# A change to a kernel

A Trainium2 kernel in raw Bass for eight cores. Each change is traced through the code before it is run; then its result is given, and at the end why.

## The inputs

The reference program's inputs, by name, type and shape, before any split over the cores:

~~~text
L0_attn_x: float32 [2, 2048, 512]
L0_attn_wq: float32 [2048, 512]
L0_attn_wk: float32 [512, 512]
L0_attn_wv: float32 [512, 512]
L0_attn_wo: float32 [512, 2048]
L0_ffn_w_up_q: int32 [2048, 512]
L0_ffn_w_up_scale: float32 [2048, 8]
L0_ffn_b_up: float32 [2048]
L0_ffn_w_up_lora_a: float32 [512, 16]
L0_ffn_w_up_lora_b: float32 [16, 2048]
L0_ffn_w_down_q: int32 [512, 2048]
L0_ffn_w_down_scale: float32 [512, 32]
L0_ffn_b_down: float32 [512]
L0_ffn_w_down_lora_a: float32 [2048, 16]
L0_ffn_w_down_lora_b: float32 [16, 512]
~~~

## The kernel

This version passes the check below. Parts that the changes do not touch are left out, as marked.

~~~python
from contextlib import ExitStack
import numpy as np
import concourse.bass as bass
from concourse import mybir
F32 = mybir.dt.float32
F32R = mybir.dt.float32r
I32 = mybir.dt.int32
ALU = mybir.AluOpType
ACT = mybir.ActivationFunctionType
NCORES = 8
P = 128
BATCH, SEQ, D = 2, 2048, 512
QUARTERS = NCORES // BATCH
OWN = SEQ // QUARTERS
PRE = SEQ - OWN
CHUNKS, OWN_CHUNKS = SEQ // P, OWN // P
PRE_CHUNKS = CHUNKS - OWN_CHUNKS
H, HKV, DH = 16, 4, 128
GROUP = H // HKV
KT = D // P
HALF = DH // 2
HID, RANK, QBLOCK = 2048, 16, 64
HT = HID // P
LN_EPS = 1e-5
# ... lines 25 to 33 stand in the diff
AHEAD = 6
Q_RING, O_RING = 4, 8
PIECES = [("k", kt) for kt in range(KT)] + [("v", kt) for kt in range(KT)] + [("q", hh) for hh in range(Q_RING)]
PROLOGUE_PIECES = [("q", 4), ("q", 5), ("o", 0), ("q", 6), ("o", 1), ("q", 7)]
# ... lines 38 to 44 left out
FFN_FIRST = len(PIECES)
# ... lines 46 to 50 left out
FFN_PIECES = []
for _side, _m in STEPS:
    if _side == "down":
        FFN_PIECES.append(("down", _m))
    elif _m % 2 == 0:
        FFN_PIECES += [("up", _m), ("up", _m + 1)]
PIECES += FFN_PIECES
PIECE = {name: p for p, name in enumerate(PIECES)}
RING = O_RING + Q_RING
def slot_of(p):
    kind, i = PIECES[p]
    if p >= FFN_FIRST:
        return FFN_SLOTS[(p - FFN_FIRST) % RING]
    if kind == "q":
        return i - Q_RING if i in (Q_RING, Q_RING + 1) else O_RING + i % Q_RING
    return {"k": i, "v": KT + i, "o": (i + 2) % O_RING}[kind]
FFN_SLOTS = [*range(O_RING, RING), *range(2, O_RING), 0, 1]
SLOT = [slot_of(p) for p in range(len(PIECES))]
# ... lines 69 to 74 stand in the diff
LORA_COLS = 2 * (D + HID)
LORA_ORDER = (0, 5, 9, 1, 6, 2, 7, 3, 8, 4)
LORA_LOADS = {4: (0, 1), 6: (2,), 7: (3,), 9: (4,), 10: (5,), 11: (6,), 13: (7,), 14: (8,)}
LORA_SPLITS = {5: (0,), 6: (1,), 8: (2,), 9: (3,), 10: (4,), 11: (5,), 13: (6,)}
LORA_LATE = {2: 7, 6: 8, 12: 9}
LORA_FIRST = 2 * W
POOL_TILES = 6
FIRST_UPS = 4
# ... lines 83 to 88 stand in the diff
H_RING = 4
TR_USES = [("x", 0)]
for _n in range(CHUNKS):
    TR_USES += [("x", _n + 1)] if _n + 1 < CHUNKS else []
    TR_USES += [("k", _n)] if _n >= PRE_CHUNKS else []
TR_USE = {name: u for u, name in enumerate(TR_USES)}
def rates():
    return np.exp2(np.float32(-8.0) * np.arange(1, H + 1, dtype=np.float32) / np.float32(H)).astype(np.float64)
def angles():
    inv = np.float32(1.0) / np.power(np.float32(10000.0), np.arange(0, DH, 2, dtype=np.float32) / np.float32(DH))
    return (np.arange(SEQ, dtype=np.float32)[:, None] * inv[None, :].astype(np.float32)).astype(np.float64)
def decay_tables():
    lam, r = rates(), np.arange(P, dtype=np.float64)
    far = PRE - 1 - np.arange(PRE, dtype=np.float64).reshape(PRE_CHUNKS, P)
# ... lines 103 to 110 left out
def first_live_heads():
    table = decay_tables()["c_k_decay"].reshape(P, CHUNKS - 1, HKV, GROUP)
    live = (table != 0.0).any(axis=0)
    assert not (live[:, :, :-1] & ~live[:, :, 1:]).any()
    return [[int(GROUP - live[n, g].sum()) for g in range(HKV)] for n in range(CHUNKS - 1)]
# ... lines 116 to 126 left out
    return sum(counts[kind](i) for kind, i in LN_STEPS[:LN_STEPS.index(step)])
# ... lines 128 to 139 left out
def program(nc, ctx, dram):
# ... lines 141 to 156 left out
    _, xt_own_r = area("xt_own", 2 * KT * OWN)
# ... lines 158 to 173 left out
    def w_full(p):
        return part(w_ring, (SLOT[p] * 2 + 1) * W, W)
# ... lines 176 to 195 left out
    ROTATED = 6144
# ... lines 197 to 199 left out
    vd = [split_tile(arena, arena_r, ROTATED + 5120 + u * 4 * W, 2 * W) for u in range(2)]
# ... lines 201 to 207 left out
    stage = [part(arena, i * W, W) for i in range(STAGES)]
# ... lines 209 to 222 left out
    w_loaded = [sem(f"w_loaded{i}") for i in range(RING)]
# ... lines 224 to 226 left out
    x_loaded = [sem(f"x_loaded{i}") for i in range(X_GROUPS)]
    ident_loaded, decays_loaded = sem("ident_loaded"), sem("decays_loaded")
    tok_tables_loaded = [sem(f"tok_tables_loaded{i}") for i in range(2)]
# ... lines 230 to 233 left out
    stage_loaded = [sem(f"stage_loaded{i}") for i in range(STAGES)]
    ln_chain, var_ready, std_ready, ln_ready = sem("ln_chain"), sem("var_ready"), sem("std_ready"), sem("ln_ready")
# ... lines 236 to 243 left out
    vd_ready, vd_hi_ready, vd_lo_ready = sem("vd_ready"), sem("vd_hi_ready"), sem("vd_lo_ready")
    sum_ready, sum_copied, sum_decayed = sem("sum_ready"), sem("sum_copied"), sem("sum_decayed")
# ... lines 246 to 255 left out
    stage_read_pool, stage_read = sem("stage_read_pool"), sem("stage_read")
# ... lines 257 to 262 left out
    def loads_until(p):
        return sum(16 if o < FFN_FIRST else 32 for o in range(p + 1) if SLOT[o] == SLOT[p])
    def multiplied(p):
        kind, i = PIECES[p]
        return {"k": (kproj_ready, CHUNKS), "v": (vproj_ready, CHUNKS), "q": (qproj_ready, i + 1),
# ... lines 268 to 274 stand in the diff
        else:
            eng.wait_ge(w_hi_ready, p + 1 - sum(o < p for o in HIGH_ON_DVE))
    def low_count(p, on_dve):
        return sum((o in LOW_ON_DVE) == on_dve for o in range(p + 1))
    def stage_used(eng, u):
        if u < POOL_TILES:
            eng.wait_ge(stage_read_pool, u + 1)
        else:
            eng.wait_ge(stage_read, u - POOL_TILES + 1)
    def lora_cols(col, count):
        first = LORA_ORDER.index(col // W) * W + col % W
        return slice(first, first + count)
    def lora_place(k):
        return lora[:, k * W:(k + 1) * W]
    def lora_needed(i):
        side, m = FFN_PIECES[i]
# ... lines 291 to 295 left out
        return max(LORA_ORDER.index(lhs // W), LORA_ORDER.index(rhs // W)) + 1
    def lora_rows(s):
        return slice(2 * RANK, STACK) if s * W < LORA_RHS["up"] else slice(0, RANK)
    def state_formed(eng, g, c):
        eng.wait_ge(sum_copied, c * HKV + HALF_ORDER.index(g) + 1)
# ... lines 301 to 304 left out
    def ln_group_of(n):
        return next(i for i, g in enumerate(LN_GROUPS) if n in g)
    def on_dve(i):
        return sum(j not in LN_ON_POOL for j in range(i + 1))
    def raw_x(n):
        return x_ring[n // 4 % 2][:, n % 4, :] if n < PRE_CHUNKS else x_own[:, n % OWN_CHUNKS, :]
    def normal_x(n):
        return x_ring[n // 4 % 2][:, n % 4, :] if n < CHUNKS else x1n[:, n % OWN_CHUNKS, :]
    def xt(n):
        if n < PRE_CHUNKS:
# ... lines 315 to 317 left out
    first_live = first_live_heads()
    starts_at = [next(n for n in range(CHUNKS - 1) if first_live[n][g] < GROUP) for g in range(HKV)]
    def live_col(n):
        if n >= PRE_CHUNKS:
            return 0
        return DH * next(g for g in range(HKV) if first_live[n][g] < GROUP)
    LATE_COLS = live_col(0)
    LATE_CHUNK = next(n for n in range(CHUNKS) if live_col(n) < LATE_COLS)
    def early(p):
        return slice(LATE_COLS if p < 2 * KT else 0, W)
# ... lines 328 to 335 stand in the diff
        assert starts_at[0] >= 3
        return bank_st[0] if n == 1 else bank_k
    def output_parts(c):
        return ((0, W),) if c < OWN_CHUNKS - 1 else ((0, W // 2), (W // 2, W))
    OUTPUTS = [(c, c0, c1) for c in range(OWN_CHUNKS) for c0, c1 in output_parts(c)]
    block = ctx.enter_context(nc.Block())
    @block.sync
    def _(sp):
        def load_piece(p):
            in_slot = [o for o in range(p) if SLOT[o] == SLOT[p]]
            if in_slot:
                sp.wait_ge(*multiplied(in_slot[-1]))
            if p < FFN_FIRST:
                cols = early(p)
                sp.dma_start(w_full(p)[:, cols], dram["w_attn"][p * P:(p + 1) * P, cols]).then_inc(w_loaded[SLOT[p]], 16)
            else:
                i = p - FFN_FIRST
                load_stage(i, dram["w_ffn"][i * P:(i + 1) * P, :], I32)
                for e in range(P // QBLOCK):
                    scales = dram["w_scale"][e:e + 1, i * W:(i + 1) * W].partition_broadcast(QBLOCK)
                    sp.dma_start(w_full(p)[e * QBLOCK:(e + 1) * QBLOCK, :], scales).then_inc(w_loaded[SLOT[p]], 16)
        def load_stage(u, source, dtype):
            if u >= STAGES:
                stage_used(sp, u - STAGES)
            elif u >= 2:
                sp.wait_ge(qd_ready, H if u == STAGES - 1 else H - GROUP)
            sp.dma_start(stage[u % STAGES][0:source.shape[0]].bitcast(dtype), source).then_inc(stage_loaded[u % STAGES], 16)
# ... lines 363 to 373 left out
        def load_q_decay(g):
            if g >= 2:
                sp.wait_ge(qd_ready, (g - 1) * GROUP)
            sp.dma_start(q_decay[g % 2].rearrange("p h i -> p (h i)"), dram["c_q_decay"][:, g * W:(g + 1) * W])\
              .then_inc(q_decay_loaded[g % 2], 16)
        def load_x(i):
            first, count = LN_GROUPS[i][0], len(LN_GROUPS[i])
            if 8 <= first < PRE_CHUNKS:
                sp.wait_ge(tr_ready, TR_USE["x", first - 7] + 1)
            rows = dram["x"][first * P:(first + count) * P, :].rearrange("(c p) d -> p c d", p=P)
            c = first % OWN_CHUNKS
# ... lines 385 to 391 stand in the diff
                  .then_inc(tok_tables_loaded[i], 16)
        load_x(0)
        sp.dma_start(ident, dram["c_ident"]).then_inc(ident_loaded, 16)
        for p in range(KT):
            load_piece(p)
# ... lines 397 to 404 stand in the diff
        load_x(3)
        load_tok_tables(1)
# ... lines 407 to 418 stand in the diff
        sp.dma_start(sin, dram["c_sin"]).then_inc(q_tables_loaded, 16)
        sp.wait_ge(tr_ready, TR_USE["x", CHUNKS - 1] + 1)
        for g in range(2):
# ... lines 422 to 425 left out
        for t in range(TASKS):
# ... lines 427 to 437 left out
            if t == 10:
                sp.wait_ge(q_scaled, H)
                sp.wait_ge(q_rotated, H)
                for i in range(STAGES):
                    load_piece(FFN_FIRST + i)
            if t == 13:
                for i in range(STAGES, FFN_AHEAD):
                    load_piece(FFN_FIRST + i)
        for i in range(FFN_AHEAD, len(FFN_PIECES)):
# ... lines 447 to 452 left out
        for i, (c, c0, c1) in enumerate(OUTPUTS):
            sp.wait_ge(out_ready, i + 1)
            sp.dma_start(dram["out"][c * P:(c + 1) * P, c0:c1], out_sb[c][:, c0:c1]).then_inc(out_stored, 16)
        sp.wait_ge(out_stored, 16 * len(OUTPUTS))
    @block.tensor
    def _(pe):
# ... lines 459 to 466 left out
        def transpose_k(n):
# ... lines 468 to 470 left out
            for g in range(HKV):
                mm = pe.transpose(bank_tr[u % 2][:, g * P:(g + 1) * P], k_tok[n % 2][2][:, g * DH:(g + 1) * DH], ident)
            mm.then_inc(tr_ready, 1)
        def project_by_token(out, n, first, kts=range(KT)):
            hi, lo = xt(n)
            c0 = live_col(n)
            for kt in kts:
# ... lines 478 to 481 left out
                mm = split_product(pe, out[:, c0:W], (hi[:, kt, :], lo[:, kt, :]), weight(first + kt, c0, W),
                                   kt == 0, kt == KT - 1)
# ... lines 484 to 489 left out
        def values(n):
            if 1 <= n <= PRE_CHUNKS:
                pe.wait_ge(v_copied, n)
# ... lines 493 to 510 stand in the diff
        def query(hh):
            p = PIECE["q", hh]
            weights_ready(pe, p)
# ... lines 514 to 521 left out
            for kt in range(KT):
                mm = split_product(pe, bank_q[hh][:, :], weight(p, kt * DH, (kt + 1) * DH),
                                   (xt_own_hi[:, kt, :], xt_own_lo[:, kt, :]), kt == 0, kt == KT - 1)
            mm.then_inc(qproj_ready, 1)
        def scores(t):
# ... lines 527 to 531 left out
            pe.wait_ge(q_lo_ready, (g + 1) * GROUP)
            cols = slice(c * P, (c + 1) * P)
            lhs = (kt_own_hi[:, g, cols], kt_own_lo[:, g, cols])
            s = q_slot(g * GROUP)
            q_hi, q_lo = (q_tile_r[:, s:s + GROUP, j, cols] for j in (0, 1))
            out = bank_sc[:, :].rearrange("p (h i) -> p h i", h=GROUP)
            split_product(pe, out, lhs, (q_hi, q_lo), True, True).then_inc(sc_ready, 1)
        def from_state(t):
            g, c = divmod(t, OWN_CHUNKS)
            pe.wait_ge(qd_ready, (g + 1) * GROUP)
# ... lines 542 to 548 left out
        def from_chunk(t):
# ... lines 550 to 557 left out
            pr_hi, pr_lo, _ = pr_tile[t % 2]
# ... lines 559 to 607 left out
        def up(m, first=0, last=OWN_CHUNKS):
# ... lines 609 to 618 left out
            cols = slice(first * P, last * P)
# ... lines 620 to 625 left out
        def down(m):
# ... lines 627 to 631 left out
            for c in range(OWN_CHUNKS):
                if m == 0 and c >= 2:
                    pe.wait_ge(h_ready, c + 1)
                h = tuple(a[:, c * P:(c + 1) * P] for a in h_tile[m % H_RING][:2])
# ... lines 636 to 641 left out
        def warm_up_clock(count):
            for _ in range(count):
# ... lines 644 to 649 left out
        project_by_token(bank_v, 0, KT, range(KT // 2))
        transpose_x(1)
        project_by_token(bank_v, 0, KT, range(KT // 2, KT)).then_inc(vproj_ready, 1)
# ... lines 653 to 663 stand in the diff
            if n + 1 < CHUNKS:
# ... lines 665 to 673 stand in the diff
            query(hh)
        scores(0)
        for t in range(TASKS):
# ... lines 677 to 692 left out
        o_project(TASKS - 1, 0, GROUP // 2)
        transpose_x1(1)
        lora_product(4)
        o_project(TASKS - 1, GROUP // 2, GROUP)
# ... lines 697 to 711 left out
    def _(dve):
        def statistics(i):
            group = LN_GROUPS[i]
            base = ln_chain_before(("statistics", i))
            if group[0] < CHUNKS:
                dve.wait_ge(x_loaded[i], 16)
            else:
                dve.wait_ge(y_added, group[-1] - CHUNKS + 1)
            for n in group:
                dve.bn_stats(ln_stats[:, n, :], raw_x(n)).then_inc(ln_chain, 1)
            dve.wait_ge(ln_chain, base + len(group))
            for n in group:
                dve.bn_aggr(ln_mv[:, n, :], ln_stats[:, n, :]).then_inc(ln_chain, 1)
            if i in LN_ON_POOL:
                return
            dve.wait_ge(ln_chain, base + 2 * len(group))
            cols = slice(group[0], group[-1] + 1)
            dve.tensor_scalar(ln_ve[:, cols], ln_mv[:, cols, 1], LN_EPS, None, ALU.add).then_inc(var_ready, 1)
        def norm_scale(i):
            group = LN_GROUPS[i]
            base = ln_chain_before(("scale", i))
            cols, count = slice(group[0], group[-1] + 1), len(group)
            dve.wait_ge(std_ready, on_dve(i))
            dve.wait_ge(var_ready, on_dve(i))
            dve.reciprocal(ln_r0[:, cols], ln_std[:, cols]).then_inc(ln_chain, 1)
            dve.wait_ge(ln_chain, base + 1)
            for n in group:
                r0 = ln_r0[:, n:n + 1]
                dve.tensor_scalar(ln_t1[:, n:n + 1], ln_ve[:, n:n + 1], r0, r0, ALU.mult, ALU.mult).then_inc(ln_chain, 1)
            dve.wait_ge(ln_chain, base + 1 + count)
            dve.tensor_scalar(ln_t0[:, cols], ln_t1[:, cols], -0.5, 1.5, ALU.mult, ALU.add).then_inc(ln_chain, 1)
            dve.wait_ge(ln_chain, base + 2 + count)
            for n in group:
                dve.tensor_scalar(ln_rstd[:, n:n + 1], ln_t0[:, n:n + 1], ln_r0[:, n:n + 1], None, ALU.mult)\
                   .then_inc(ln_chain, 1)
            dve.wait_ge(ln_chain, base + 2 + 2 * count)
            for n in group:
                ins = dve.tensor_scalar(ln_nmr[:, n:n + 1], ln_mv[:, n, 0:1], ln_rstd[:, n:n + 1], -1.0,
                                        ALU.mult, ALU.mult)
            ins.then_inc(ln_ready, 1)
        def high_weight(p):
            dve.wait_ge(w_loaded[SLOT[p]], loads_until(p))
            cols = early(p)
            dve.tensor_copy(w_hi(p)[:, cols], w_full(p)[:, cols]).then_inc(w_hi_dve, 1)
        def low_weight(p):
            high_part_made(dve, p)
            lo, full, hi = (t[:, early(p)] for t in (w_lo(p), w_full(p), w_hi(p)))
            dve.tensor_tensor(lo, full, hi.bitcast(F32), ALU.subtract).then_inc(w_lo_dve, 1)
        def low_of_transposed(name):
# ... lines 761 to 763 left out
            if kind == "x":
                hi, lo = xt(n)
            else:
                cols = slice(n % OWN_CHUNKS * P, (n % OWN_CHUNKS + 1) * P)
# ... lines 768 to 778 stand in the diff
                return ap[:, c0:W].rearrange("p (h a i) -> p h a i", h=heads, a=2)
            def table(t, *lead):
                ap = t[:, n, :]
                for _ in lead:
                    ap = ap.unsqueeze(1)
                return ap.to_broadcast([P, *lead, HALF])
            src, dst, other = halves(key_bank(n)[:, :]), halves(k_tok[n % 2][2]), halves(rot_b(n))
            dve.tensor_tensor(dst, src, table(cos_tok, heads, 2), ALU.mult)
            dve.scalar_tensor_tensor(other[:, :, 0, :], src[:, :, 1, :], -1.0, table(sin_tok, heads), ALU.mult, ALU.mult)
            dve.tensor_tensor(other[:, :, 1, :], src[:, :, 0, :], table(sin_tok, heads), ALU.mult).then_inc(k_rotated, 1)
        def low_keys(n):
            dve.wait_ge(k_hi_ready, n + 1)
            if n >= PRE_CHUNKS:
# ... lines 792 to 800 stand in the diff
            dve.wait_ge(v_hi_ready, OWN_CHUNKS)
            dve.tensor_tensor(v_own_lo[:, c, :], bank_v[:, :], v_own_hi[:, c, :].bitcast(F32), ALU.subtract)\
               .then_inc(v_lo_dve, 1)
        def decay_sums(c, u):
            if c == 0 and u == 0:
                dve.wait_ge(decays_loaded, 32)
            for g in HALVES[u]:
                dve.wait_ge(sum_copied, c * HKV + HALF_ORDER.index(g) + 1)
                s = bank_st[g][:, :].rearrange("p (h e) -> p h e", e=DH)
                dec = block_decay[:, g * GROUP:(g + 1) * GROUP].unsqueeze(2).to_broadcast([P, GROUP, DH])
                dve.tensor_tensor(s, s, dec, ALU.mult).then_inc(sum_decayed, 1)
        def scale_query(hh):
# ... lines 813 to 817 left out
            dve.tensor_tensor(q, q, cos, ALU.mult).then_inc(q_scaled, 1)
# ... lines 819 to 823 left out
        def low_query(hh):
            dve.wait_ge(q_hi_ready, hh + 1)
            hi, lo = q_tile_r[:, q_slot(hh), 0, :], q_tile_r[:, q_slot(hh), 1, :]
            dve.tensor_tensor(lo, bank_q[hh][:, :], hi.bitcast(F32), ALU.subtract).then_inc(q_lo_ready, 1)
        def decay_query(hh):
            g, h = divmod(hh, GROUP)
# ... lines 830 to 836 left out
            dve.tensor_tensor(qd, q, dec, ALU.mult).then_inc(qd_ready, 1)
        def mask_scores(t):
# ... lines 839 to 842 left out
            dve.tensor_tensor(bank_sc[:, :], bank_sc[:, :], mask[g % 2], ALU.mult).then_inc(masked, 1)
        def low_scores(t):
            dve.wait_ge(pr_hi_ready, t + 1)
            hi, lo, _ = pr_tile[t % 2]
            dve.tensor_tensor(lo, bank_sc[:, :], hi.bitcast(F32), ALU.subtract).then_inc(pr_lo_ready, 1)
        def low_output(t):
            dve.wait_ge(o_hi_ready, t + 1)
            hi, lo, _ = o_tile[t % 2]
            dve.tensor_tensor(lo, bank_ob[:, :], hi.bitcast(F32), ALU.subtract).then_inc(o_lo_ready, 1)
# ... lines 852 to 864 stand in the diff
        def low_x1(c):
            dve.wait_ge(x1t_hi_ready, c + 1)
            cols = slice(c * P, (c + 1) * P)
            dve.tensor_tensor(xt_own_lo[:, :, cols], by_kt(bank_tr[c % 2][:, :]), xt_own_hi[:, :, cols].bitcast(F32),
                              ALU.subtract).then_inc(x1t_lo_ready, 1)
        def high_hidden(m):
            dve.wait_ge(h_ready, m + 1)
            hi, _, full = h_tile[m % H_RING]
            dve.tensor_copy(hi, full).then_inc(h_hi_ready, 1)
        dve.memset(warm_up[:, 0:1], 1.0).then_inc(warm, 1)
        dve.memset(minus_center, -CENTER).then_inc(warm, 1)
# ... lines 876 to 879 left out
        statistics(0)
        norm_scale(0)
        low_weight(0)
# ... lines 883 to 918 stand in the diff
            if n + 4 < CHUNKS:
                if n % 2 == 0:
# ... lines 921 to 926 stand in the diff
            rotate_keys(n)
            decay_sums(n - PRE_CHUNKS - 1, 1)
            low_decayed(n - 1, 1)
# ... lines 930 to 934 left out
            if n < CHUNKS - 1:
                low_keys(n)
# ... lines 937 to 949 left out
        for t in range(TASKS):
            hh = t + AHEAD
            late = Q_SLOTS < hh <= H and (hh - 1) % GROUP == 0
# ... lines 953 to 969 left out
            if t == 13:
                add_output(0)
                statistics(X_GROUPS)
            if t == 14:
                norm_scale(X_GROUPS)
                whole_weight(1)
                add_output(1)
                statistics(X_GROUPS + 1)
        norm_scale(X_GROUPS + 1)
        whole_weight(2)
        add_output(2)
        statistics(X_GROUPS + 2)
# ... lines 982 to 985 left out
        statistics(X_GROUPS + 3)
        norm_scale(X_GROUPS + 2)
        norm_scale(X_GROUPS + 3)
        whole_weight(4)
# ... lines 990 to 1000 stand in the diff
            dve.tensor_tensor(out_sb[c][:, c0:c1], bank_acc[c][:, c0:c1], x_own[:, c, c0:c1], ALU.add)\
               .then_inc(out_ready, 1)
    @block.scalar
    def _(act):
        def root(i):
            cols = slice(LN_GROUPS[i][0], LN_GROUPS[i][-1] + 1)
            act.wait_ge(ln_chain, ln_chain_before(("statistics", i)) + 2 * len(LN_GROUPS[i]))
            act.activation(ln_std[:, cols], ln_mv[:, cols, 1], ACT.Sqrt, bias=ln_eps[:, 0:1]).then_inc(std_ready, 1)
        def normalize(n):
            i = ln_group_of(n)
            if i in LN_ON_POOL:
                act.wait_ge(ln_ready_pool, LN_ON_POOL.index(i) + 1)
            else:
                act.wait_ge(ln_ready, on_dve(i))
            if PRE_CHUNKS <= n < CHUNKS:
# ... lines 1016 to 1018 left out
        def high_weight(p):
            if p < FFN_FIRST:
                act.wait_ge(w_loaded[SLOT[p]], loads_until(p))
            else:
                act.wait_ge(wf_ready, p - FFN_FIRST + 1)
            cols = early(p)
            act.copy(w_hi(p)[:, cols], w_full(p)[:, cols]).then_inc(w_hi_ready, 1)
        def high_of_transposed(name):
# ... lines 1027 to 1029 left out
            if kind == "x":
                hi = xt(n)[0]
                if 2 <= n < PRE_CHUNKS:
                    act.wait_ge(vproj_ready, n - 1)
            else:
                hi = kt_own_hi[:, :, n % OWN_CHUNKS * P:(n % OWN_CHUNKS + 1) * P]
            act.copy(hi, by_kt(bank_tr[u % 2][:, :])).then_inc(tr_hi_ready, 1)
        def high_keys(n):
            act.wait_ge(k_added, n + 1)
            hi, _, full = (t[:, live_col(n):W] for t in k_tok[n % 2])
            act.copy(hi, full).then_inc(k_hi_ready, 1)
        def copy_values(n):
# ... lines 1042 to 1060 stand in the diff
            if hh == 0:
                act.wait_ge(k_added, CHUNKS)
            if hh >= 2:
                act.wait_ge(q_added, hh - 1)
            lo, hi = slice(0, HALF), slice(HALF, DH)
            act.copy(rot_b(hh)[lo], bank_q[hh][hi, :])
            act.copy(rot_b(hh)[hi], bank_q[hh][lo, :]).then_inc(q_swapped, 1)
        def high_query(hh):
            act.wait_ge(q_added, hh + 1)
            if hh >= Q_SLOTS:
                act.wait_ge(sc_ready, (hh // GROUP - 1) * OWN_CHUNKS)
# ... lines 1072 to 1086 left out
        def center_stage(i):
            u = i
            act.wait_ge(stage_loaded[u % STAGES], (u // STAGES + 1) * 16)
            act.activation(stage[u % STAGES], stage[u % STAGES].bitcast(I32), ACT.Identity, bias=minus_center)\
               .then_inc(stage_centered, 1)
        def prepare(i):
            high_weight(FFN_FIRST + i)
# ... lines 1094 to 1106 left out
        act.activation(warm_up[:, 1:2], warm_up[:, 0:1], ACT.Sqrt)
        root(0)
        high_weight(0)
        normalize(0)
# ... lines 1111 to 1154 stand in the diff
                high_of_transposed(("k", n))
            if n < CHUNKS - 2:
                normalize(n + 2)
            if 7 <= n < 11:
                high_weight(2 * KT + n - 7)
        for u in range(2):
            copy_sums(OWN_CHUNKS - 1, u)
        for hh in range(AHEAD):
# ... lines 1163 to 1167 left out
            high_weight(PIECE[PROLOGUE_PIECES[hh]])
        high_query(AHEAD - 1)
        for t in range(TASKS):
            for name in STEP_PIECES[t]:
                high_weight(PIECE[name])
# ... lines 1173 to 1206 left out
        for i, (side, m) in enumerate(STEPS):
            if side == "up":
                hidden(m)
            if i + FFN_AHEAD - 1 < len(FFN_PIECES):
                prepare(i + FFN_AHEAD - 1)
# ... lines 1212 to 1214 left out
    def _(pool):
        def low_weight(p):
            high_part_made(pool, p)
            lo, full, hi = (t[:, early(p)] for t in (w_lo(p), w_full(p), w_hi(p)))
            pool.tensor_tensor(lo, full, hi.bitcast(F32), ALU.subtract).then_inc(w_lo_pool, 1)
        def norm_scale(i):
            group = LN_GROUPS[i]
            k, cols, count = LN_ON_POOL.index(i) + 1, slice(group[0], group[-1] + 1), len(group)
            eps, power, zero = ln_eps[:, 0:count], ln_power[:, 0:count], ln_zero[:, 0:count]
            pool.wait_ge(ln_chain, ln_chain_before(("statistics", i)) + 2 * count)
            pool.tensor_tensor(ln_ve[:, cols], ln_mv[:, cols, 1], eps, ALU.add).then_inc(ln_ve_pool, 1)
            pool.wait_ge(ln_ve_pool, k)
            pool.tensor_tensor(ln_rstd[:, cols], ln_ve[:, cols], power, ALU.pow).then_inc(ln_rstd_pool, 1)
            pool.wait_ge(ln_rstd_pool, k)
            pool.tensor_tensor(ln_t0[:, cols], ln_mv[:, cols, 0], ln_rstd[:, cols], ALU.mult).then_inc(ln_mr_pool, 1)
            pool.wait_ge(ln_mr_pool, k)
            pool.tensor_tensor(ln_nmr[:, cols], zero, ln_t0[:, cols], ALU.subtract).then_inc(ln_ready_pool, 1)
        def add_keys(n):
            pool.wait_ge(k_rotated, n + 1)
# ... lines 1234 to 1247 stand in the diff
                heads = slice((g % 2 + 1) * GROUP - live, (g % 2 + 1) * GROUP)
                v = v_tok[n % 2][:, g * DH:(g + 1) * DH].unsqueeze(1).to_broadcast([P, live, DH])
                dec = k_decay[:, n, (g + 1) * GROUP - live:(g + 1) * GROUP].unsqueeze(2).to_broadcast([P, live, DH])
                ins = pool.tensor_tensor(dst[:, heads, :], v, dec, ALU.mult)
            ins.then_inc(vd_ready, 1)
        def low_values(n):
            c = n - PRE_CHUNKS
            pool.wait_ge(v_hi_ready, c + 1)
            pool.tensor_tensor(v_own_lo[:, c, :], v_tok[n % 2], v_own_hi[:, c, :].bitcast(F32), ALU.subtract)\
                .then_inc(v_lo_pool, 1)
        def turn_query(hh):
# ... lines 1259 to 1261 left out
            pool.tensor_tensor(rot_b(hh), rot_b(hh), sin, ALU.mult).then_inc(q_rotated, 1)
        def low_lora(k):
            pool.wait_ge(lora_hi_ready, k + 1)
            rows = lora_rows(LORA_ORDER[k])
            lo = lora_place(k)[rows]
            pool.tensor_tensor(lo, lora_stage[k % 2][rows], lo.bitcast(F32), ALU.subtract).then_inc(lora_lo_ready, 1)
            pool.wait_ge(lora_lo_ready, k + 1)
        def scale_weight(i):
            p, u = FFN_FIRST + i, i
            pool.wait_ge(stage_centered, i + 1)
            pool.wait_ge(w_loaded[SLOT[p]], loads_until(p))
            pool.tensor_tensor(w_full(p), stage[u % STAGES], w_full(p), ALU.mult).then_inc(stage_read_pool, 1)
        def low_hidden(m):
            pool.wait_ge(h_hi_ready, m + 1)
            hi, lo, full = h_tile[m % H_RING]
            pool.tensor_tensor(lo, full, hi.bitcast(F32), ALU.subtract).then_inc(h_lo_ready, 1)
        def residual(c):
            pool.wait_ge(xn_ready, CHUNKS + c + 1)
            pool.wait_ge(b_down_loaded, 16)
            pool.tensor_tensor(x_own[:, c, :], x_own[:, c, :], b_down, ALU.add).then_inc(res_ready, 1)
        pool.wait_ge(warm, 6)
        pool.wait_ge(ln_ready, 1)
# ... lines 1284 to 1307 stand in the diff
                norm_scale(ln_group_of(n + 3))
            if 7 <= n < 11:
                low_weight(2 * KT + n - 7)
        for hh in range(AHEAD):
            turn_query(hh)
            low_weight(PIECE[PROLOGUE_PIECES[hh]])
        for t in range(TASKS):
            for name in STEP_PIECES[t]:
                low_weight(PIECE[name])
# ... lines 1317 to 1325 left out
            if t in (12, 13):
                scale_weight((t - 12) * 2)
                scale_weight((t - 12) * 2 + 1)
        for i in range(FFN_AHEAD - 1):
            if i == STAGES:
                scale_weight(4)
                scale_weight(5)
            low_weight(FFN_FIRST + i)
        for i, (side, m) in enumerate(STEPS):
# ... lines 1335 to 1338 left out
            if i in LORA_LATE:
                pool.wait_ge(h_lo_ready, sum(s == "up" for s, _ in STEPS[:i + 1]))
                pool.wait_ge(w_lo_pool, low_count(FFN_FIRST + i + FFN_AHEAD - 1, False))
# ... lines 1342 to 1395 left out
~~~

## The check

Each version is built for the chip and then run in the instruction-level simulator with its race detector on. The run must end, and the outputs must be finite and agree with the reference within bounds. A version can fail by a data race, a semaphore race, a deadlock, NaN or inf, wrong values, a read of memory that it has not written, or a refusal by the build. The simulator fills memory that was never written with NaN and refuses most reads of bytes that still belong to an earlier tile. The race detector takes semaphore waits and drains, with what follows from them, as order. Queue order serves between TensorE's matmuls and transposes, except in the row-tile case below; on another engine it does not order a compute instruction's write after an earlier compute instruction's read, whatever the distance. It also counts as data races, when nothing orders them, two engines on one PSUM bank and 32-partition quadrant, reads included; two matmuls from different row tiles of one tiling mode into one bank and quadrant; and two Pool instructions in which different Q7 cores both read or both write the same 16 partitions, the cores being counted from each operand's start partition. A wait on an engine's compute instruction covers its earlier compute instructions. Most reads of SBUF or PSUM bytes last written under another tensor's name are refused, padding included.

## Change 1, to the kernel above

~~~diff
--- before.py
+++ after.py
@@ -25,9 +25,9 @@
 W = 512
 TASKS = HKV * OWN_CHUNKS
 LN_CHUNKS = CHUNKS + OWN_CHUNKS
-X_GROUPS = 1 + CHUNKS // 2
-LN_GROUPS = ((0,), (1,)) + tuple((n, n + 1) for n in range(2, CHUNKS, 2)) + tuple((n,) for n in range(CHUNKS, LN_CHUNKS))
-LN_ON_POOL = (3, 4, 5)
+X_GROUPS = 2 + CHUNKS // 2
+LN_GROUPS = ((0,), (1,), (2,), (3,)) + tuple((n, n + 1) for n in range(4, CHUNKS, 2)) + tuple((n,) for n in range(CHUNKS, LN_CHUNKS))
+LN_ON_POOL = (4, 5, 6)
 LN_STEPS = [(kind, i) for i in range(len(LN_GROUPS)) for kind in ("statistics", "scale")
             if kind == "statistics" or i not in LN_ON_POOL]
 LN_STEPS[-3:-1] = LN_STEPS[-2:-4:-1]
@@ -69,6 +69,7 @@
 CENTER = 7.5
 HALVES = ((2, 3), (0, 1))
 HALF_ORDER = [g for half in HALVES for g in half]
+PREFIX_UNITS = ((2,), (3,), (0, 1))
 STAGES = 4
 SLICE_TILES = W // P
 STACK = 3 * RANK
@@ -83,6 +84,7 @@
 WARM_UPS = (6, 4)
 PAIR_COLS = 2 * P
 FFN_AHEAD = 6
+SCALE_AHEAD = 2
 LORA_LHS = {"up": 0, "down": D}
 LORA_RHS = {"up": D + HID, "down": D + 2 * HID}
 Q_SLOTS = 2 * GROUP
@@ -268,7 +270,7 @@
                 "o": (yb_ready, (i // GROUP + 1) * OWN_CHUNKS), "up": (up_ready, i // 2 * 2 + 2),
                 "down": (down_done, i + 1)}[kind]
     HIGH_ON_DVE = (1,)
-    LOW_ON_DVE = (0, 1, 4, 5, 7)
+    LOW_ON_DVE = (0, 1, 3, 6, 7)
     def high_part_made(eng, p):
         if p in HIGH_ON_DVE:
             eng.wait_ge(w_hi_dve, HIGH_ON_DVE.index(p) + 1)
@@ -328,8 +330,16 @@
     late_hi, late_lo, late_full = (
         w[:, 0:2 * KT * 2 * W].rearrange("p (s j c) -> p s j c", s=2 * KT, j=2)[:, :, j, 0:LATE_COLS]
         for w, j in ((w_ring_r, 0), (w_ring_r, 1), (w_ring, 1)))
-    def live_vd(n, u):
-        return DH * next(h for h in range(2 * GROUP) if h % GROUP >= first_live[n][HALVES[u][h // GROUP]])
+    def units(n):
+        return PREFIX_UNITS if n < PRE_CHUNKS else HALVES
+    def unit_of(n, g):
+        return next(i for i, unit in enumerate(units(n)) if g in unit)
+    def units_until(n, i=-1):
+        return sum(len(units(m)) for m in range(n)) + range(len(units(n)))[i] + 1
+    def unit_vd(n, i):
+        unit = units(n)[i]
+        live = [(g % 2 * GROUP + first_live[n][g]) * DH for g in unit if first_live[n][g] < GROUP]
+        return vd[0 if unit[0] in HALVES[0] else 1], slice(live[0], (unit[-1] % 2 + 1) * W)
     def q_slot(hh):
         return hh % Q_SLOTS
     def key_bank(n):
@@ -385,7 +395,7 @@
             dst = (x_own if first >= PRE_CHUNKS else x_ring[first // 4 % 2])[:, c:c + count, :]
             sp.dma_start(dst, rows).then_inc(x_loaded[i], 16)
         def load_tok_tables(i):
-            chunks = slice(0, 4) if i == 0 else slice(4, CHUNKS)
+            chunks = slice(0, 2) if i == 0 else slice(2, CHUNKS)
             cols = slice(chunks.start * HALF, chunks.stop * HALF)
             for t, name in ((cos_tok, "c_cos_tok"), (sin_tok, "c_sin_tok")):
                 sp.dma_start(t[:, chunks, :].rearrange("p n i -> p (n i)"), dram[name][:, cols])\
@@ -397,8 +407,7 @@
         load_x(1)
         for p in range(KT, 2 * KT):
             load_piece(p)
-            if p == KT + 1:
-                load_tok_tables(0)
+        load_tok_tables(0)
         load_x(2)
         sp.dma_start(k_decay.rearrange("p n h -> p (n h)"), dram["c_k_decay"]).then_inc(decays_loaded, 16)
         sp.dma_start(block_decay, dram["c_block_decay"]).then_inc(decays_loaded, 16)
@@ -407,12 +416,13 @@
         late = dram["w_attn"][0:2 * KT * P, 0:LATE_COLS].rearrange("(s p) c -> p s c", p=P)
         sp.dma_start(late_full, late).then_inc(late_loaded, 16)
         load_x(4)
+        load_x(5)
         for i in range(ln_group_of(PRE_CHUNKS), X_GROUPS):
             load_x(i)
         for p in range(2 * KT, RING):
             load_piece(p)
         sp.dma_start(b_up, dram["b_up"]).then_inc(ffn_tables_loaded, 16)
-        for i in range(5, ln_group_of(PRE_CHUNKS)):
+        for i in range(6, ln_group_of(PRE_CHUNKS)):
             load_x(i)
         sp.wait_ge(tr_ready, TR_USE["x", PRE_CHUNKS - 1] + 1)
         sp.dma_start(cos, dram["c_cos"]).then_inc(q_tables_loaded, 16)
@@ -493,18 +503,20 @@
             if n > PRE_CHUNKS:
                 pe.wait_ge(v_hi_ready, n - PRE_CHUNKS)
             project_by_token(bank_v, n, KT).then_inc(vproj_ready, 1)
-        def state_sums(n, halves=(0, 1)):
+        def state_sums(n, groups=HALF_ORDER):
             pe.wait_ge(k_lo_ready, n + 1)
             k_hi, k_lo, _ = k_tok[n % 2]
-            for u in halves:
-                pe.wait_ge(vd_lo_ready, 2 * n + u + 1)
+            for i, unit in enumerate(units(n)):
+                if unit[0] not in groups:
+                    continue
+                pe.wait_ge(vd_lo_ready, units_until(n, i))
                 if n >= PRE_CHUNKS:
-                    pe.wait_ge(sum_decayed, (n - PRE_CHUNKS) * HKV + 2 * u + 2)
-                for g in HALVES[u]:
+                    pe.wait_ge(sum_decayed, (n - PRE_CHUNKS) * HKV + HALF_ORDER.index(unit[-1]) + 1)
+                for g in unit:
                     if first_live[n][g] == GROUP:
                         continue
                     cols, c0 = slice(g * DH, (g + 1) * DH), first_live[n][g] * DH
-                    v = tuple(t[:, g % 2 * W + c0:(g % 2 + 1) * W] for t in vd[u][:2])
+                    v = tuple(t[:, g % 2 * W + c0:(g % 2 + 1) * W] for t in vd[0 if g in HALVES[0] else 1][:2])
                     mm = split_product(pe, bank_st[g][:, c0:W], (k_hi[:, cols], k_lo[:, cols]), v,
                                        n == starts_at[g], n >= PRE_CHUNKS - 1, skip_group_check=True)
                 mm.then_inc(sum_ready, 1)
@@ -653,11 +665,11 @@
         keys(1)
         values(1)
         transpose_x(2)
-        state_sums(0, (0,))
+        state_sums(0, HALVES[0])
         keys(2)
-        state_sums(0, (1,))
+        state_sums(0, HALVES[1])
+        values(2)
         transpose_x(3)
-        values(2)
         state_sums(1)
         for n in range(3, CHUNKS):
             keys(n)
@@ -665,9 +677,9 @@
                 transpose_x(n + 1)
             values(n)
             if n >= PRE_CHUNKS:
-                state_sums(n - 1, (0,))
+                state_sums(n - 1, HALVES[0])
                 transpose_k(n)
-                state_sums(n - 1, (1,))
+                state_sums(n - 1, HALVES[1])
             else:
                 state_sums(n - 1)
         for hh in range(AHEAD):
@@ -768,11 +780,11 @@
                 hi, lo = kt_own_hi[:, :, cols], kt_own_lo[:, :, cols]
             dve.tensor_tensor(lo, by_kt(bank_tr[u % 2][:, :]), hi.bitcast(F32), ALU.subtract).then_inc(tr_lo_ready, 1)
         def rotate_keys(n):
-            if n in (0, 4):
-                dve.wait_ge(tok_tables_loaded[n // 4], 32)
+            if n in (0, 2):
+                dve.wait_ge(tok_tables_loaded[n // 2], 32)
             dve.wait_ge(kproj_ready, n + 1)
             if n >= 2:
-                dve.wait_ge(sum_ready, 2 * (n - 1))
+                dve.wait_ge(sum_ready, units_until(n - 2))
             c0 = live_col(n)
             heads = HKV - c0 // DH
             def halves(ap):
@@ -792,9 +804,10 @@
                 dve.wait_ge(tr_ready, TR_USE["k", n] + 1)
             hi, lo, full = (t[:, live_col(n):W] for t in k_tok[n % 2])
             dve.tensor_tensor(lo, full, hi.bitcast(F32), ALU.subtract).then_inc(k_lo_ready, 1)
-        def low_decayed(n, u):
-            dve.wait_ge(vd_hi_ready, 2 * n + u + 1)
-            hi, lo, full = (t[:, live_vd(n, u):2 * W] for t in vd[u])
+        def low_decayed(n, i):
+            dve.wait_ge(vd_hi_ready, units_until(n, i))
+            tile, cols = unit_vd(n, i)
+            hi, lo, full = (t[:, cols] for t in tile)
             dve.tensor_tensor(lo, full, hi.bitcast(F32), ALU.subtract).then_inc(vd_lo_ready, 1)
         def low_last_values():
             c = OWN_CHUNKS - 1
@@ -852,13 +865,14 @@
         def add_output(c):
             dve.wait_ge(yb_ready, TASKS - OWN_CHUNKS + c + 1)
             dve.tensor_tensor(x_own[:, c, :], x_own[:, c, :], bank_y[c][:, :], ALU.add).then_inc(y_added, 1)
+        def scale_weight(i):
+            p, u = FFN_FIRST + i, i
+            dve.wait_ge(stage_loaded[u % STAGES], (u // STAGES + 1) * 16)
+            dve.wait_ge(w_loaded[SLOT[p]], loads_until(p))
+            dve.scalar_tensor_tensor(w_full(p), stage[u % STAGES].bitcast(I32), CENTER, w_full(p), ALU.subtract, ALU.mult)\
+               .then_inc(stage_read, 1)
         def whole_weight(i):
             p, u = FFN_FIRST + i, i
-            if i >= POOL_TILES:
-                dve.wait_ge(stage_loaded[u % STAGES], (u // STAGES + 1) * 16)
-                dve.wait_ge(w_loaded[SLOT[p]], loads_until(p))
-                dve.scalar_tensor_tensor(w_full(p), stage[u % STAGES].bitcast(I32), CENTER, w_full(p), ALU.subtract, ALU.mult)\
-                   .then_inc(stage_read, 1)
             stage_used(dve, u)
             dve.wait_ge(lora_ready, i + 1)
             dve.tensor_tensor(w_full(p), bank_lora[i % 2][:, :], w_full(p), ALU.add).then_inc(wf_ready, 1)
@@ -883,36 +897,40 @@
         high_weight(1)
         low_weight(1)
         low_of_transposed(("x", 0))
+        low_weight(3)
         statistics(1)
         norm_scale(1)
-        low_weight(4)
-        low_weight(5)
-        rotate_keys(0)
+        low_weight(6)
         low_weight(7)
         low_of_transposed(("x", 1))
+        rotate_keys(0)
         statistics(2)
         norm_scale(2)
         low_keys(0)
         low_decayed(0, 0)
+        low_decayed(0, 1)
         low_of_transposed(("x", 2))
+        low_decayed(0, 2)
+        statistics(3)
         rotate_keys(1)
-        low_decayed(0, 1)
-        statistics(3)
+        norm_scale(3)
+        low_decayed(1, 0)
+        low_decayed(1, 1)
+        low_keys(1)
         rotate_keys(2)
-        low_decayed(1, 0)
-        low_keys(1)
+        low_decayed(1, 2)
         low_of_transposed(("x", 3))
-        low_decayed(1, 1)
+        statistics(4)
         low_keys(2)
-        statistics(4)
+        statistics(5)
         for n in range(3, PRE_CHUNKS + 1):
+            low_decayed(n - 1, 0)
+            low_decayed(n - 1, 1)
             rotate_keys(n)
-            for u in range(2):
-                low_decayed(n - 1, u)
+            low_decayed(n - 1, 2)
             low_of_transposed(("x", n + 1))
             if n == PRE_CHUNKS:
                 low_of_transposed(("k", n))
-            low_keys(n)
             if n == 3:
                 dve.wait_ge(late_hi_ready, 1)
                 dve.tensor_tensor(late_lo, late_full, late_hi.bitcast(F32), ALU.subtract).then_inc(late_lo_ready, 1)
@@ -921,6 +939,7 @@
                     statistics(ln_group_of(n + 4))
                 elif ln_group_of(n + 3) not in LN_ON_POOL:
                     norm_scale(ln_group_of(n + 3))
+            low_keys(n)
         for n in range(PRE_CHUNKS + 1, CHUNKS):
             decay_sums(n - PRE_CHUNKS - 1, 0)
             low_decayed(n - 1, 0)
@@ -990,11 +1009,15 @@
         low_x1(2)
         low_x1(3)
         whole_weight(5)
+        for i in range(POOL_TILES, FFN_AHEAD + SCALE_AHEAD):
+            scale_weight(i)
         for i, (side, m) in enumerate(STEPS):
             if side == "up":
                 high_hidden(m)
             if i + FFN_AHEAD < len(FFN_PIECES):
                 whole_weight(i + FFN_AHEAD)
+            if i + FFN_AHEAD + SCALE_AHEAD < len(FFN_PIECES):
+                scale_weight(i + FFN_AHEAD + SCALE_AHEAD)
         dve.wait_ge(res_ready, OWN_CHUNKS)
         for i, (c, c0, c1) in enumerate(OUTPUTS):
             dve.wait_ge(acc_ready, c + 1)
@@ -1042,19 +1065,21 @@
             act.wait_ge(vproj_ready, n + 1)
             if n < CHUNKS - 1:
                 if n >= 2:
-                    act.wait_ge(vd_ready, 2 * (n - 1))
+                    act.wait_ge(vd_ready, units_until(n - 2))
                 if n >= PRE_CHUNKS + 2:
                     act.wait_ge(v_lo_pool, n - PRE_CHUNKS - 1)
                 act.copy(v_tok[n % 2][:, live_col(n):W], bank_v[:, live_col(n):W]).then_inc(v_copied, 1)
             if n >= PRE_CHUNKS:
                 act.copy(v_own_hi[:, n - PRE_CHUNKS, :], bank_v[:, :]).then_inc(v_hi_ready, 1)
-        def high_decayed(n, u):
-            act.wait_ge(vd_ready, 2 * n + u + 1)
-            hi, _, full = (t[:, live_vd(n, u):2 * W] for t in vd[u])
+        def high_decayed(n, i):
+            act.wait_ge(vd_ready, units_until(n, i))
+            tile, cols = unit_vd(n, i)
+            hi, _, full = (t[:, cols] for t in tile)
             act.copy(hi, full).then_inc(vd_hi_ready, 1)
         def copy_sums(c, u):
             for g in HALVES[u]:
-                act.wait_ge(sum_ready, 2 * (PRE_CHUNKS - 1 + c) + u + 1)
+                n = PRE_CHUNKS - 1 + c
+                act.wait_ge(sum_ready, units_until(n, unit_of(n, g)))
                 act.copy(state(g, c), bank_st[g][:, :]).then_inc(sum_copied, 1)
         def swap_query(hh):
             act.wait_ge(qproj_ready, hh + 1)
@@ -1111,44 +1136,49 @@
         high_weight(2)
         high_of_transposed(("x", 0))
         high_weight(3)
+        high_weight(4)
         root(1)
-        high_weight(4)
         high_weight(5)
+        high_weight(6)
         normalize(1)
-        high_weight(6)
         high_weight(7)
         high_of_transposed(("x", 1))
         copy_values(0)
         high_keys(0)
         root(2)
         high_decayed(0, 0)
+        high_decayed(0, 1)
         normalize(2)
+        high_decayed(0, 2)
+        copy_values(1)
         high_of_transposed(("x", 2))
-        copy_values(1)
-        high_decayed(0, 1)
+        high_decayed(1, 0)
+        root(3)
+        high_decayed(1, 1)
+        high_keys(1)
         normalize(3)
+        high_decayed(1, 2)
+        copy_values(2)
         high_of_transposed(("x", 3))
-        high_decayed(1, 0)
-        high_keys(1)
-        high_decayed(1, 1)
-        copy_values(2)
         high_keys(2)
         normalize(4)
         for n in range(3, CHUNKS):
             if n > PRE_CHUNKS:
                 copy_sums(n - PRE_CHUNKS - 1, 0)
-            high_decayed(n - 1, 0)
-            if n > PRE_CHUNKS:
+                high_decayed(n - 1, 0)
                 copy_sums(n - PRE_CHUNKS - 1, 1)
-            high_decayed(n - 1, 1)
+                high_decayed(n - 1, 1)
+            else:
+                for i in range(len(PREFIX_UNITS)):
+                    high_decayed(n - 1, i)
             if n % 2 == 1 and n + 3 < CHUNKS and ln_group_of(n + 3) not in LN_ON_POOL:
                 root(ln_group_of(n + 3))
             if n < CHUNKS - 1:
                 high_of_transposed(("x", n + 1))
-            copy_values(n)
             if n == 3:
                 act.wait_ge(late_loaded, 16)
                 act.copy(late_hi, late_full).then_inc(late_hi_ready, 1)
+            copy_values(n)
             if n < CHUNKS - 1:
                 high_keys(n)
             if n >= PRE_CHUNKS:
@@ -1234,14 +1264,15 @@
             c0 = live_col(n)
             k = k_tok[n % 2][2][:, c0:W]
             pool.tensor_tensor(k, k, rot_b(n)[:, c0:W], ALU.add).then_inc(k_added, 1)
-        def decay_values(n, u):
+        def decay_values(n, i):
             pool.wait_ge(v_copied, n + 1)
             if n == 0:
                 pool.wait_ge(decays_loaded, 32)
+            unit = units(n)[i]
             if n >= 1:
-                pool.wait_ge(sum_ready, 2 * (n - 1) + u + 1)
-            dst = vd[u][2].rearrange("p (h e) -> p h e", e=DH)
-            for g in HALVES[u]:
+                pool.wait_ge(sum_ready, units_until(n - 1, unit_of(n - 1, unit[-1])))
+            dst = (vd[0] if unit[0] in HALVES[0] else vd[1])[2].rearrange("p (h e) -> p h e", e=DH)
+            for g in unit:
                 live = GROUP - first_live[n][g]
                 if live == 0:
                     continue
@@ -1284,24 +1315,22 @@
         for p in range(KT):
             if p not in LOW_ON_DVE:
                 low_weight(p)
-        pool.wait_ge(ln_ready, 2)
         for p in range(KT, 2 * KT):
             if p not in LOW_ON_DVE:
                 low_weight(p)
         add_keys(0)
-        for u in range(2):
-            decay_values(0, u)
+        for i in range(3):
+            decay_values(0, i)
         decay_values(1, 0)
+        decay_values(1, 1)
         add_keys(1)
-        decay_values(1, 1)
-        norm_scale(3)
+        decay_values(1, 2)
+        norm_scale(4)
         for n in range(2, CHUNKS):
-            if 2 < n <= PRE_CHUNKS:
-                pool.wait_ge(vd_lo_ready, 2 * (n - 1) + 1)
             add_keys(n)
             if n < CHUNKS - 1:
-                for u in range(2):
-                    decay_values(n, u)
+                for i in range(len(units(n))):
+                    decay_values(n, i)
             if PRE_CHUNKS <= n < CHUNKS - 1:
                 low_values(n)
             if n % 2 == 1 and n + 3 < CHUNKS and ln_group_of(n + 3) in LN_ON_POOL:
~~~

### Trace

1. Hunks in order.
- Constants: `X_GROUPS` 9→10; chunks 2 and 3 become single LN groups; pool groups become 4,5,6. `PREFIX_UNITS` and `SCALE_AHEAD = 2` are new. `LOW_ON_DVE` becomes (0,1,3,6,7).
- Helpers `units`, `unit_of`, `units_until`, `unit_vd` replace `live_vd`; they index `vd` and count `vd_*` and `sum_ready`.
- SP: token tables split at chunk 2; `load_x(5)` added; the late range starts at 6.
- PE: `state_sums` runs by unit; `values(2)` precedes `transpose_x(3)`.
- DVE: `rotate_keys` and `low_decayed` counts, `scale_weight` split out of `whole_weight`, prologue and loop reordered.
- ACT: `copy_values`, `high_decayed`, `copy_sums` counts and order.
- Pool: `decay_values` by unit; waits on `ln_ready` 2 and on `vd_lo_ready` removed.

2. LN groups. They are (0),(1),(2),(3),(4,5),(6,7),(8,9),(10,11),(12,13),(14,15), then 16..19. Pool keeps the same chunks, 4 to 9. DVE program order: stat/scale 0,1,2,3, stat 4, stat 5; n=4 stat 6, n=6 stat 7, n=7 scale 7, n=8 stat 8, n=9 scale 8, n=10 stat 9, n=11 scale 9. This is the order of `LN_STEPS`, so the `ln_chain` bases hold. ACT roots are 0,1,2,3, then 7,8,9, matching `on_dve`. Pool scales are 4, 5 (n=3), 6 (n=5).

3. Loads. SP issues groups 0..5, then 8,9, then 6,7, each once. Group 6 starts at chunk 8 and waits for the transpose of chunk 1, which covers the pair 0,1 it overwrites. Tables: `n in (0, 2)` waits `tok_tables_loaded[n // 2]` at 32; chunks 0,1 come from the first slice, 2 on from the second.

4. Could a unit have no live head, leaving `mm`, `ins` or `live[0]` undefined? Rates are 2^(-(h+1)/2). For chunk 0 the distance is 1408 to 1535. Groups 2 and 3 start at h=8 (0.0442·1408 ≈ 62), live. Group 1 has h=7 (0.0625·1408 = 88, exp ≈ 6e-39, nonzero in fp32 with subnormals), live; h=6 gives 124, dead. The old `live_vd` also needed a live head in (0,1). So every unit has one. Group 0 starts near n=8, after key chunk 1 has left `bank_st[0]`.

5. `unit_vd` columns. (2,) gives `vd[0]` 0:512; (3,) gives `vd[0]` 512:1024; (0,1) at n=0 gives `vd[1]` 896:1024, exactly what Pool writes for group 1 with one live head. At n=8: group 0 first live 3, group 1 first live 0, so 384:1024, contiguous and all written. At n=12 (2,3) gives 0:1024.

6. Counts. `units_until(0)` = 3, (1) = 6, (11) = 36, (12) = 38. `sum_ready` rises once per unit: `state_sums(0, HALVES[0])` gives 1,2, `HALVES[1]` gives 3. The seam: `decay_values(12, 0)` waits `units_until(11, unit_of(11, 3))` = 35, covering groups 2 and 3. `copy_sums(0,0)` waits 34 and 35; groups 0,1 wait 36. `sum_decayed` terms remain 2 and 4.

7. Is an early overwrite of `vd` possible with finer units? `decay_values(1,0)` waits `sum_ready` 1, after the group 2 matmuls, which waited `vd_lo_ready` 1, itself after ACT's read. Unit 1's matmuls use other columns. `high_decayed(1,0)` waits `vd_ready` 4, so it inherits that order.

8. Removed Pool waits. `add_keys(n)` touches `k_tok` and `rot_b`, keyed by `k_rotated`, not by `vd`. `rotate_keys(n)` waits for all sums of n-2, hence `k_lo_ready` n-1; it also follows `low_keys(n-1)` on DVE, whose wait on `k_hi_ready` implies the earlier add read its `rot_b`. The `ln_ready` 2 wait stood before weight splits that use no LN data. Both only paced the queue.

9. Weights. DVE lows run 0,1,3,6,7, Pool 2,4,5, ACT highs 0,2,3,4,5,6,7, all ascending, so the ordinal counts agree. DVE `low_weight(3)` precedes `statistics(1)`; ACT makes high 3 before `root(1)`. `low_weight(7)` needs ACT past `normalize(1)`, whose scale is earlier on DVE.

10. Prologue cycle? ACT `high_keys(0)` needs `add_keys(0)`, which needs `rotate_keys(0)`, ahead of statistics 2. `transpose_x(2)` needs `normalize(2)`; DVE scale 2 needs `root(2)`, which sits before it on ACT. DVE `norm_scale(3)` needs `root(3)`, which follows ACT's `high_decayed(1,0)`, needing `vd_ready` 4: Pool needs `sum_ready` 1, from `vd_lo_ready` 1, earlier on DVE. `high_keys(1)` needs `add_keys(1)` after `rotate_keys(1)`, before scale 3. `rotate_keys(2)` needs `sum_ready` 3, from `low_decayed(0,2)`, earlier. Pool `norm_scale(4)` needs statistics 4, before `low_keys(2)`. No cycle.

11. Loop. n=3: DVE `low_decayed(2,0)` needs `decay_values(2,0)`, `sum_ready` 4, from `state_sums(1)`, whose inputs `k_lo_ready` 2 and `vd_lo_ready` 6 are earlier. ACT's late copy precedes `copy_values(3)` and depends on a DMA only; DVE's late subtract waits for it. n=12: `low_keys(12)` waits for `transpose_k(12)`, which follows sums needing `vd_lo_ready` 35, already issued; `low_of_transposed(("k", 12))` still precedes it. n=13 uses `HALVES` everywhere.

12. Moving `values(2)` ahead of `transpose_x(3)`: it needs `v_copied` 2, from ACT before x2's high part. ACT's x3 copy still waits `vproj_ready` 2, protecting the earlier two-deep operand.

13. FFN. There are 32 pieces. Scales 6,7 precede the loop; trip i makes i+8, ending with 31 at i=23. `whole_weight(j)` for j≥6 runs at i=j-6, two trips after its scale, and `stage_used(dve, u)` waits `stage_read`, closing the same-engine read after write. Its load waits remain inside `scale_weight`; the instruction's operands are unchanged.

14. Could scaling two ahead deadlock? Piece i+8 takes the slot of piece i-4 (ring 12). Its load waits for that piece's multiplication. The `STEPS` construction is left out; pieces come in pairs of ups, so with alternating steps a release can lag by about two, at step i-2. DVE has then issued whole weights through i+5 and every earlier `high_hidden`, so PE can reach it. First trips: piece 8's slot 6 held o12, needing `yb_ready` 16; its stage waits `stage_read_pool` 5, made by Pool's tile 4 after lows 0..3, whose wholes precede the loop. SP lines 447–452 are left out.

15. Weighing: no fault survives. The riskiest new access is Pool's per-unit overwrite of `vd`, closed by `pool.wait_ge(sum_ready, units_until(n - 1, unit_of(n - 1, unit[-1])))`; next is the scale lookahead, whose remaining doubt is in unprinted lines. The forecast is a pass.

Verdict before the run: it passes the check (chance of passing: 82 in 100).

### Result

The version passed the check. It also gave the right result on a Trainium2 chip.

## Why change 1 passed

A near version deadlocked:

~~~text
DeadlockException: Deadlock detected!
simulate(): machine quiescent with 20 timeline(s) still parked — deadlock:
  core 0 I-138: parked on SemWait { wait: SyncWait { sync_type: semaphore, id: 153, ant_name: Some("tr_ready"), wait_mode: sem_ge_imm, wait_value: Some(12), wait_reg: None }, receive_overhead_ns: 0 }
  core 0 I-2787: parked on SemWait { wait: SyncWait { sync_type: semaphore, id: 144, ant_name: Some("ln_chain"), wait_mode: sem_ge_imm, wait_value: Some(34), wait_reg: None }, receive_overhead_ns: 7 }
[cut]
~~~

From that version to this one:

~~~diff
--- before.py
+++ after.py
@@ -923,4 +923,5 @@
         statistics(4)
         low_keys(2)
+        statistics(5)
         for n in range(3, PRE_CHUNKS + 1):
             low_decayed(n - 1, 0)
~~~

The near version broke the layer-norm bookkeeping. Splitting chunks 2 and 3 into single groups moves (6, 7) to group 5. In the DVE loop, `statistics(ln_group_of(n + 4))` runs only for even n, first at n=4, which is group 6. Group 5's statistics must therefore come earlier, from the added `statistics(5)`.

Every `ln_chain` target is a fixed count of the steps before it. Groups 0 to 3 add 2 for statistics and 4 for scale each, 24 in all. Statistics 4 and 5 add 4 each, giving 28 and then 32.

Without the line the count stays at 28. `statistics(6)` adds its two `bn_stats`, reaching 30, and waits for 32 + 2 = 34. That is the printed `ln_chain` wait of 34: no other `ln_chain` wait in the printed code has that target, so it is DVE's. Pool's `norm_scale(5)` would need 28 + 4 = 32 and would park too; its entry would fall in the cut part. The printed `tr_ready` wait of 12 equals `TR_USE["x", PRE_CHUNKS - 1] + 1`, likely SP waiting behind the stalled transposes.

The deciding rule comes from the code: `statistics` waits for counts summed over `LN_STEPS`, so every listed step must run in that order. The message confirms the number.

The trace in hindsight. The forecast was right. Step 2 decided it: it listed "stat 4, stat 5; n=4 stat 6" against `LN_STEPS`, which is exactly what the near version broke, though it did not give the counts 28, 32 and 34.

Step 11 is false in "n=13 uses `HALVES` everywhere": `copy_sums(0, u)` at n=13 waits 34, 35 and 36, counted in `PREFIX_UNITS`. Step 13 claims "two trips after its scale" for all j≥6, but this holds only for j≥8: scales 6 and 7 run before the loop and their whole weights at trips 0 and 1.

Step 14 rested on the left-out `STEPS` and SP lines and guessed the lag. It also counts one whole weight too few: in trip i, `whole_weight(i + FFN_AHEAD)`, number i+6, precedes the scale of piece i+8. The run settles that the scale lookahead does not deadlock in the simulator, and the chip run also ended with the right result.

To carry over. When layer-norm groups are split or renumbered, list each engine's statistics and scale calls against `LN_STEPS` and check that every group's statistics runs once, in order, including the group that falls between the prologue and the first loop trip.
